# A change to a kernel

A Trainium2 kernel in raw Bass. Each change is traced through the code before it is run; then its result is given, and at the end why.

## The inputs

From the reference program:

~~~python
kernel_name = 'mk_vit_tower_d1_tok_img768_r4_e5d518'
~~~

The reference program's inputs, by name, type and shape:

~~~text
x: float32 [16, 2, 128, 128]
L0_tok_proj_w: float32 [192, 512]
L0_tok_proj_b: float32 [192]
L0_tok_pos_emb: float32 [1, 64, 192]
L0_attn_in_proj_w: float32 [768, 192]
L0_attn_conv_w: float32 [384, 1, 4]
L0_attn_conv_b: float32 [384]
L0_attn_x_proj_w: float32 [80, 384]
L0_attn_dt_proj_w: float32 [384, 48]
L0_attn_dt_proj_b: float32 [384]
L0_attn_A_log: float32 [384, 16]
L0_attn_D: float32 [384]
L0_attn_out_proj_w: float32 [192, 384]
L0_attn_alpha: float32 [384]
L0_attn_feature_gating: float32 [384]
L0_ffn_gate_w: float32 [8, 192]
L0_ffn_w1: float32 [8, 512, 192]
L0_ffn_w2: float32 [8, 192, 512]
L0_ffn_w3: float32 [8, 512, 192]
L0_ffn_ws1: float32 [512, 192]
L0_ffn_ws2: float32 [192, 512]
L0_ffn_ws3: float32 [512, 192]
~~~

## The kernel

This version passes the check below. Parts that the changes do not touch are left out, as marked.

~~~python
import numpy as np
import concourse.bass as bass
import concourse.mybir as mybir
from concourse.alu_op_type import AluOpType as ALU
from contextlib import ExitStack
F32 = mybir.dt.float32
F32R = mybir.dt.float32r
I32 = mybir.dt.int32
U32 = mybir.dt.uint32
ACT = mybir.ActivationFunctionType
AX = mybir.AxisListType
B, C_IN, IMG, PATCH = 16, 2, 128, 16
S = (IMG // PATCH) ** 2
D = 192
DA, DB = 128, D - 128
PD = C_IN * PATCH * PATCH
PK = PD // 128
T = B * S
TT = T // 128
G = 2
GT = T // G
GB = B // G
TPG = TT // G
I = 384
IC = I // 128
N = 16
R = 48
K = 4
NQ = 4
Q = N // NQ
E = 8
HID = 512
# ... lines 33 to 38 stand in the diff
def program(nc, xT_d, projT_d, projb_d, pos_d, inT_d, par_d, xpT_d, dtT_d, outT_d, gateT_d, w13T_d, w2T_d, out_d):
    ctx = ExitStack()
    with ctx:
        def sb(name, shape, dt=F32):
            return ctx.enter_context(nc.sbuf_tensor(name, shape, dt))
# ... lines 44 to 51 stand in the diff
        at = [front_at]
        def place(name, shape, dt=F32):
            size = -(-4 * int(np.prod(shape[1:])) // 32) * 32
            t = nc.alloc_sbuf_tensor_at(name, shape, dt, offset=at[0])
            at[0] += size
            return t
        projT = place("projT", [128, PK, D])
        inTa = place("inTa", [DA, 2 * I])
        inTb = place("inTb", [DB, 2 * I])
# ... lines 61 to 65 left out
        at[0] = front_at
# ... lines 67 to 70 left out
        at[0] = scan_at
# ... lines 72 to 75 left out
        states = place("states", [128, 3, NQ * GT])
        bc = place("bc", [128, 2, 2, NQ, GT])
        assert at[0] <= scan_at + 4 * (E + 1) * W13
        at[0] = scan_at
        w13 = place("w13", [128, E + 1, 3, 2 * HID], F32R)
# ... lines 81 to 84 left out
        gateTa = sb("gateTa", [DA, E])
        gateTb = sb("gateTb", [DB, E])
        w2_at = -(-nc.sbuf_base // 32) * 32
        w2 = sb("w2", [128, E + 1, HC * D])
        ident = sb("ident", [128, 128])
        ones = sb("ones", [128, 128])
        before = sb("before", [128, 128])
        iota_i = sb("iota_i", [128, SLOT_TILES], I32)
        iota = sb("iota", [128, SLOT_TILES])
# ... lines 94 to 100 stand in the diff
        rstd = sb("rstd", [128, TT])
        xnT = sb("xnT", [128, 2, T])
        ssm = sb("ssm", [R + 2 * N, G, GT])
        sg_at = -(-nc.sbuf_base // 32) * 32
        sg = sb("sg", [128, G, IC, GT])
        lg = sb("lg", [128, TT, E])
        sc = sb("sc", [128, TT, E])
        red = sb("red", [128, 4, TT])
# ... lines 109 to 115 stand in the diff
        rank = sb("rank", [128, TT, E])
        cnt = sb("cnt", [128, E])
        gt = sb("gt", [128, E * TT])
        ntile = sb("ntile", [128, E])
        tend = sb("tend", [128, E])
        base = sb("base", [128, E])
# ... lines 122 to 129 stand in the diff
        ysb = sb("ysb", [128, 2, D])
        at[0] = sg_at
        sa = place("sa", [128, 2, HID])
# ... lines 133 to 145 stand in the diff
        def state(r):
            return states[:, r, :]
        ld_x = [sem(f"ld_x{g}") for g in range(G)]
# ... lines 149 to 151 left out
        ld_w2 = sem("ld_w2")
        raw_ld = [sem(f"raw_ld{r}") for r in range(STAGE)]
        high_ok = sem("high_ok")
        low_ok = [sem(f"low_ok{half}") for half in range(2)]
# ... lines 156 to 166 left out
        xnT_ok = sem("xnT_ok")
# ... lines 168 to 184 left out
        u_ok = sem("u_ok")
        decay_free = sem("decay_free")
        state_free = sem("state_free")
        decay_ok = sem("decay_ok")
# ... lines 189 to 191 left out
        y_ok = sem("y_ok")
        op_mm = sem("op_mm")
# ... lines 194 to 199 stand in the diff
        mcum_ok = sem("mcum_ok")
        rank_mm = sem("rank_mm")
# ... lines 202 to 204 left out
        xs_ld = [sem(f"xs_ld{r}") for r in range(2)]
        xs_tr = sem("xs_tr")
# ... lines 207 to 212 left out
        hm_tr = sem("hm_tr")
        hT_ok = sem("hT_ok")
# ... lines 215 to 236 stand in the diff
            act.wait_ge(raw_ld[v % STAGE], raw_count(v))
            act.activation(w13[:, e, 2 * half, :], raw[:, v % STAGE, :], ACT.Copy).then_inc(high_ok, 1)
        def raw_count(v):
            return 16 * sum(1 + HALVES[x][1] for x in range(v % STAGE, v + 1, STAGE))
# ... lines 241 to 246 stand in the diff
        def wait(eng, signal, count):
            if not isinstance(count, int) or count > 0:
                eng.wait_ge(signal, count)
        block = ctx.enter_context(nc.Block())
        def stage_loop(eng, parts, between=None):
            def step(s, r, ends):
# ... lines 253 to 265 stand in the diff
        def _(sp):
            xT_v = xT_d.rearrange("(k p) t -> p k t", p=128)
            sp.dma_start(xT[:, :, 0:GT], xT_v[:, :, 0:GT]).then_inc(ld_x[0], 16)
            sp.dma_start(xT[:, :, GT:T], xT_v[:, :, GT:T]).then_inc(ld_x[1], 16)
            def load_half(v):
                e, half = HALVES[v]
                old = v - STAGE
                wait(sp, low_ok[old % 2], old // 2 + 1)
                if half == 0:
                    sp.dma_start(raw[:, v % STAGE, :], w13T_d[e, 0:DA, :]).then_inc(raw_ld[v % STAGE], 16)
                else:
                    for rows in (slice(0, DB), slice(DB, 128)):
                        sp.dma_start(raw[rows, v % STAGE, :], w13T_d[e, DA:D, :]).then_inc(raw_ld[v % STAGE], 16)
# ... lines 279 to 283 left out
            for g in range(G):
                sp.wait_ge(ssm_ok, g + 1)
# ... lines 286 to 288 left out
                if g == 0:
                    sp.wait_ge(patch_mm, TT)
                    sp.wait_ge(bc_st[0], 32)
                    for r in range(2):
                        load_quad(r, r)
            for e in range(E + 1):
                sp.dma_start(w2[:, e, :].rearrange("p (c d) -> p c d", c=HC),
                             w2T_d[e].rearrange("(c p) d -> p c d", p=128)).then_inc(ld_w2, 16)
            sp.wait_ge(dt_lin, IC * G)
            for v in range(STAGE):
                load_half(v)
            sp.wait_ge(bc_st[1], 32)
            with sp.Fori(0, G * Q // 2 - 1) as zz:
# ... lines 302 to 332 stand in the diff
            chain(pool.tensor_scalar(veps[:, sl], mv[:, sl, 1], EPS, 1.0, ALU.add, ALU.mult))
            pool.tensor_tensor(rstd[:, sl], veps[:, sl], neghalf[:, :], ALU.pow).then_inc(rstd_ok, 1)
        def scan_inputs(pool, g):
            with pool.Fori(0, Q // 2) as jj:
                for r in range(2):
                    pool.wait_ge(bc_ld[r], 32 * (Q // 2) * g + 32 + jj * 32)
                    for i in range(IC):
                        n = r * IC + i
                        pool.wait_ge(state_free, STEPS * g + n + 1 + jj * (2 * IC))
                        pool.tensor_tensor(
                            state(n % 3).rearrange("p (n t) -> p n t", n=NQ),
                            u[:, g, i, :].unsqueeze(1).to_broadcast([128, NQ, GT]),
                            bc[:, r, 0, :, :], ALU.mult).then_inc(dbu_ok, 1)
        @block.gpsimd
        def _(pool):
            link = [0]
            def chain(ins):
                link[0] += 1
                ins.then_inc(pool_c, 1)
                pool.wait_ge(pool_c, link[0])
            chain(pool.memset(ident[:, :], 0.0))
            pool.affine_select(out=ident[:, :], in_=ident[:, :], compare_op=ALU.not_equal, fill=1.0, base=0,
                               pattern=[[-1, 128]], channel_multiplier=1).then_inc(ident_ok, 1)
            pool.memset(neghalf[:, :], -0.5).then_inc(ident_ok, 1)
            chain(pool.memset(before[:, :], 1.0))
            pool.affine_select(out=before[:, :], in_=before[:, :], compare_op=ALU.is_gt, fill=0.0, base=0,
# ... lines 359 to 369 stand in the diff
                    pool.wait_ge(dt_ok, IC * g + i + 1)
# ... lines 371 to 381 stand in the diff
                for k in range(2):
# ... lines 383 to 403 stand in the diff
            def chain(ins):
                link[0] += 1
                ins.then_inc(act_c, 1)
                act.wait_ge(act_c, link[0])
            act.dma_start(projT[:, :, :], projT_d.rearrange("(k p) d -> p k d", p=128)).then_inc(ld_proj, 16)
            act.dma_start(projb[:, :], projb_d.partition_broadcast(128)).then_inc(ld_proj, 16)
            for half in range(2):
                act.dma_start(posb[half * S:(half + 1) * S, :], pos_d).then_inc(ld_proj, 16)
            act.dma_start(inTa[:, :], inT_d[0:DA, :]).then_inc(ld_par, 16)
            act.dma_start(inTb[:, :], inT_d[DA:D, :]).then_inc(ld_par, 16)
            act.dma_start(par[:, :, :], par_d.rearrange("(i p) n -> p i n", p=128)).then_inc(ld_par, 16)
            act.dma_start(xpT[:, :, :], xpT_d.rearrange("(i p) n -> p i n", p=128)).then_inc(ld_mid, 16)
            act.dma_start(dtT[:, :], dtT_d).then_inc(ld_mid, 16)
            act.dma_start(outT[:, :, :], outT_d.rearrange("(i p) n -> p i n", p=128)).then_inc(ld_mid, 16)
# ... lines 418 to 426 stand in the diff
            act.wait_ge(pads_ok, 1)
            for g in range(G):
                transposed_to_sbuf(act, g)
                for m in range(2 * IC):
                    n = 2 * IC * g + m
                    act.wait_ge(in_mm, n + 1)
                    if m < IC:
                        act.activation(hp[:, g, m, :, K - 1:],
                                       ps[:, 4 + n % 4, :].rearrange("p (b s) -> p b s", b=GB),
                                       ACT.Copy).then_inc(hidden_ok, 1)
                    else:
                        act.activation(sg[:, g, m - IC, :], ps[:, 4 + n % 4, :], ACT.Silu).then_inc(hidden_ok, 1)
# ... lines 439 to 456 left out
            for g in range(G):
                act.wait_ge(dt_ok, IC * (g + 1))
                with act.Fori(0, Q // 2) as jj:
                    for n in range(2 * IC):
                        r, i = n // IC, n % IC
                        act.wait_ge(decay_free, STEPS * g + n + 1 + jj * (2 * IC))
                        for q in range(NQ):
                            last = act.activation(
                                decay(n % 2)[:, q, :, 1:],
# ... lines 466 to 476 stand in the diff
                    source = xnT[:, :, 128 * s:128 * (s + 1)]
                else:
                    act.wait_ge(xs_tr, s + (1 - TT))
                    source = ps[:, 4, 0:256].rearrange("p (k n) -> p k n", k=2)
                act.activation(xs_high[:, r, :, :], source, ACT.Copy).then_inc(x_high_ok, 1)
            def silu(s, r):
                act.wait_ge(up_a, s + 1)
                wait(act, hm_ok, s - 1)
                act.activation(sa[:, r, :], ps[:, r, :], ACT.Silu).then_inc(sa_ok, 1)
            def h_copy(s, r):
                act.wait_ge(hm_tr, s + 1)
# ... lines 488 to 503 stand in the diff
            def chain(ins):
                link[0] += 1
                ins.then_inc(dve_c, 1)
                dve.wait_ge(dve_c, link[0])
            def layer_norm(n):
                tiles = range(TPG * (n % G), TPG * (n % G) + TPG)
                for t in tiles:
                    last = dve.bn_stats(stats[:, t, :], h0[:, t, :])
                chain(last)
                for t in tiles:
                    last = dve.bn_aggr(mv[:, t, :], stats[:, t, :])
                last.then_inc(aggr_ok, 1)
            def normed(n):
# ... lines 517 to 523 stand in the diff
            dve.memset(hp[:, :, :, :, 0:K - 1].rearrange("p g i b s -> p (g i b) s"), 0.0).then_inc(pads_ok, 1)
            dve.wait_ge(ld_proj, 64)
            chain(dve.tensor_tensor(posb[:, :], posb[:, :], projb[:, :], ALU.add))
            for g in range(G):
                for t in range(TPG * g, TPG * (g + 1)):
                    dve.wait_ge(patch_mm, t + 1)
                    dve.tensor_tensor(h0[:, t, :], ps[:, t % 2, 0:D], posb[:, :], ALU.add).then_inc(h0_ok, 1)
                if g:
                    normed(0)
                dve.wait_ge(h0_ok, TPG * (g + 1))
# ... lines 534 to 539 left out
            def scan_coefficients(g):
                dve.wait_ge(xp_mm, g + 1)
                dve.tensor_copy(ssm[:, g, :], ps[0:R + 2 * N, 0, :]).then_inc(ssm_ok, 1)
# ... lines 543 to 561 left out
            for i in range(IC):
                dve.tensor_scalar(diagD[:, i, :], ident[:, :], par[:, i, P_D:P_D + 1], None, ALU.mult).then_inc(diag_ok, 1)
            scan_coefficients(1)
            for g in range(G):
                for i in range(IC):
# ... lines 567 to 569 left out
                    end = dt[:, g, i, S - 1::S]
                    dve.tensor_scalar(end, end, par[:, i, P_ALPHA:P_ALPHA + 1], None, ALU.mult).then_inc(dt_ok, 1)
            dve.wait_ge(expA_ok, 1)
            dve.tensor_scalar(negA[:, :, :], negA[:, :, :], -1.0, None, ALU.mult).then_inc(negA_ok, 1)
            for g in range(G):
                with dve.Fori(0, Q // 2) as jj:
                    for n in range(2 * IC):
                        r, i = n // IC, n % IC
                        s = STEPS * g + n
                        dve.wait_ge(decay_ok, s + 1 + jj * (2 * IC))
                        dve.wait_ge(dbu_ok, s + 1 + jj * (2 * IC))
                        dve.tensor_tensor_scan(state(n % 3), decays[:, n % 2, :], state(n % 3), 0.0,
                                               ALU.mult, ALU.add).then_inc(decay_free, 1)
                        dve.wait_ge(decay_free, s + 3 + jj * (2 * IC))
                        dve.tensor_tensor(state(n % 3), state(n % 3),
                                          bc[:, r, 1, :, :].rearrange("p n t -> p (n t)"),
                                          ALU.mult).then_inc(cs_ok, 1)
            dve.wait_ge(hidden_ok, 2 * IC * G)
            for g in range(G):
                dve.wait_ge(state_free, STEPS * (g + 1) + 3)
                for i in range(IC):
                    dve.tensor_tensor(sg[:, g, i, :], ps[:, YBANK[g] + i, :], sg[:, g, i, :], ALU.mult).then_inc(yevac, 1)
                dve.wait_ge(yevac, IC * (g + 1))
                for i in range(IC):
                    end = sg[:, g, i, S - 1::S]
                    dve.tensor_scalar(end, end, par[:, i, P_FG:P_FG + 1], None, ALU.mult).then_inc(y_ok, 1)
            dve.wait_ge(xn_tr, G)
            for g in range(G):
                for t in range(TPG * g, TPG * (g + 1)):
                    dve.wait_ge(op_mm, t + 1)
                    dve.tensor_tensor(h0[:, t, :], ps[:, OBANK[t % 2], 0:D], h0[:, t, :], ALU.add).then_inc(h1_ok, 1)
                if g:
# ... lines 602 to 614 stand in the diff
            def top_two():
                dve.wait_ge(lexp_ok, 1)
                chain(dve.tensor_reduce(red[:, 1, :], sc[:, :, :], AX.X, ALU.add))
                chain(dve.reciprocal(red[:, 1, :], red[:, 1, :]))
                chain(dve.tensor_tensor(sc[:, :, :], sc[:, :, :], over_e(red[:, 1, :]), ALU.mult))
                for t in range(TT):
                    last = dve.max(m8[:, t, :], sc[:, t, :])
                chain(last)
                for t in range(TT):
                    last = dve.max_index(ix[:, t, :], m8[:, t, :], sc[:, t, :])
                chain(last)
            def one_hots():
                for k in range(2):
                    last = dve.tensor_copy(ixf[:, k, :], ix[:, :, k])
                chain(last)
                for k in range(2):
                    last = dve.tensor_tensor(hot[:, k, :, :], iota[:, 0:E].unsqueeze(1).to_broadcast([128, TT, E]),
# ... lines 632 to 634 left out
                chain(dve.tensor_tensor(msum[:, :, :], hot[:, 0, :, :], hot[:, 1, :, :], ALU.add))
                for t in range(TT):
                    ins = dve.tensor_tensor(mcum[:, t + 1, :], mcum[:, t, :], msum[:, t, :], ALU.add)
# ... lines 638 to 640 left out
                        ins.then_inc(mcum_ok, 1)
            def token_weights():
# ... lines 643 to 655 stand in the diff
                chain(dve.tensor_reduce(ntile[:, :], gt_v, AX.X, ALU.add))
# ... lines 657 to 663 stand in the diff
                    last = dve.tensor_tensor(hot[:, k, :, :], hot[:, k, :, :], rank[:, :, :], ALU.mult)
                chain(last)
                chain(dve.tensor_reduce(posf[:, :, :], hot[:, :, :, :], AX.X, ALU.add))
                dve.tensor_copy(pos_i[:, :, :], posf[:, :, :]).then_inc(pos_ok, 1)
# ... lines 668 to 677 stand in the diff
                    source = xnT[:, :, 128 * s:128 * (s + 1)]
                else:
                    source = ps[:, 4, 0:256].rearrange("p (k n) -> p k n", k=2)
                dve.tensor_tensor(xs_low[:, r, :, :], source, xs_high[:, r, :, :].bitcast(F32),
                                  ALU.subtract).then_inc(x_low_ok, 1)
            def gated(s, r):
                dve.wait_ge(up_c, s + 1)
                dve.wait_ge(sa_ok, s + 1)
# ... lines 686 to 714 stand in the diff
                g = n % G
# ... lines 716 to 726 stand in the diff
                if t % TPG == 0:
                    pe.wait_ge(ld_x[t // TPG], 16)
                if t >= 2:
                    pe.wait_ge(h0_ok, t - 1)
                for k in range(PK):
                    last = pe.matmul(ps[:, t % 2, 0:D], xT[:, k, 128 * t:128 * (t + 1)], projT[:, k, :],
                                     start=(k == 0), stop=(k == PK - 1))
                last.then_inc(patch_mm, 1)
            pe.wait_ge(ident_ok, 2)
            for g in range(G):
                transposes(g)
                pe.wait_ge(xnT_ok, 2 * (g + 1))
# ... lines 739 to 750 left out
            pe.wait_ge(xnT_ok, 2 * G)
            for g in range(G):
                pe.wait_ge(h_ok, g + 1)
                for i in range(IC):
                    last = pe.matmul(ps[0:R + 2 * N, 0, :], xpT[:, i, :], h[:, g, i, :], start=(i == 0), stop=(i == IC - 1))
                last.then_inc(xp_mm, 1)
# ... lines 757 to 763 left out
            for g in range(G):
# ... lines 765 to 767 left out
                with pe.Fori(0, Q // 2) as jj:
                    for n in range(2 * IC):
                        pe.wait_ge(cs_ok, STEPS * g + n + 1 + jj * (2 * IC))
                        for q in range(NQ):
                            last = pe.matmul(ps[:, YBANK[g] + n % IC, :], ident[:, :], state(n % 3)[:, q * GT:(q + 1) * GT],
                                             start=False, stop=True, skip_group_check=True)
                        last.then_inc(state_free, 1)
            for t in range(TT):
                g, q = t // TPG, t % TPG
                if q == 0:
                    pe.wait_ge(y_ok, IC * (g + 1))
                if t >= 2:
                    pe.wait_ge(h1_ok, t - 1)
                for i in range(IC):
# ... lines 782 to 796 stand in the diff
                pe.wait_ge(xs_ld[r], s * 8 + (16 - 8 * r - 8 * TT))
# ... lines 798 to 823 stand in the diff
                for c in range(HC):
# ... lines 825 to 854 stand in the diff
           L0_attn_alpha, L0_attn_feature_gating, L0_ffn_gate_w, L0_ffn_w1, L0_ffn_w2, L0_ffn_w3,
           L0_ffn_ws1, L0_ffn_ws2, L0_ffn_ws3):
    import concourse.bacc as bacc
    from concourse.bass_utils import run_bass_kernel_spmd
# ... lines 859 to 866 stand in the diff
        "projT": a(L0_tok_proj_w).T,
        "projb": a(L0_tok_proj_b),
        "pos": a(L0_tok_pos_emb)[0],
        "inT": a(L0_attn_in_proj_w).T,
        "params": np.concatenate([a(L0_attn_conv_w)[:, 0], col(L0_attn_conv_b), col(L0_attn_dt_proj_b),
                                  a(L0_attn_A_log), col(L0_attn_D), col(L0_attn_alpha),
                                  col(L0_attn_feature_gating)], axis=1),
        "xpT": a(L0_attn_x_proj_w).T,
        "dtT": a(L0_attn_dt_proj_w).T,
# ... lines 876 to 882 stand in the diff
    args = [nc.dram_tensor("in_" + n, laid[n].shape, F32, kind="ExternalInput").ap() for n in _ARRAYS]
    out = nc.dram_tensor("out", (T, D), F32, kind="ExternalOutput").ap()
    program(nc, *args, out)
    r = run_bass_kernel_spmd(nc, [{"in_" + n: v for n, v in laid.items()}], core_ids=[0])
    return r.results[0]["out"].reshape(B, S, D)
~~~

## The check

Each version is built for the chip and then run in the instruction-level simulator with its race detector on. The run must end, and the outputs must be finite and agree with the reference within bounds. A version can fail by a data race, a semaphore race, a deadlock, NaN or inf, wrong values, a read of memory that it has not written, or a refusal by the build. The simulator fills memory that was never written with NaN and refuses most reads of bytes that still belong to an earlier tile.

## Change 1, to the kernel above

~~~diff
--- before.py
+++ after.py
@@ -33,6 +33,8 @@
 HC = HID // 128
 SLOT_TILES = 2 * T // 128 + E
 TILES = TT + SLOT_TILES
+ROW = 2 * DA + 4
+FIRST_EXPERT, WEIGHT, TOKEN = 2 * DA, 2 * DA + 1, 2 * DA + 3
 EPS = 1e-5
 PARAMS = K + 1 + 1 + N + 1 + 1 + 1
 P_CW, P_CB, P_DTB, P_A, P_D, P_ALPHA, P_FG = 0, K, K + 1, K + 2, K + 2 + N, K + 3 + N, K + 4 + N
@@ -44,8 +46,8 @@
         def sem(name):
             return ctx.enter_context(nc.semaphore(name))
         bc_d = nc.dram_tensor("bc_scratch", [2, G * N, GT], F32).ap()
-        rows_d = nc.dram_tensor("rows_scratch", [TILES * 128, 2 * DA], F32).ap()
-        y_d = nc.dram_tensor("y_scratch", [TILES * 128, D], F32).ap()
+        rows_d = nc.dram_tensor("rows_scratch", [SLOT_TILES * 128, ROW], F32).ap()
+        sum_d = nc.dram_tensor("sum_scratch", [T + 128, D], F32).ap()
         STAGE = 3
         front_at = -(-nc.sbuf_base // 32) * 32
         sb("front_memory", [128, 3584])
@@ -94,7 +96,7 @@
         steps = sb("steps", [128, TT])
         neghalf = sb("neghalf", [128, TPG])
         h0 = sb("h0", [128, TT, D])
-        xn = sb("xn", [128, TT, 2 * DA])
+        xn = sb("xn", [128, TT, ROW])
         stats = sb("stats", [128, TT, 6])
         mv = sb("mv", [128, TT, 2])
         veps = sb("veps", [128, TT])
@@ -109,7 +111,6 @@
         m8 = sb("m8", [128, TT, 8])
         ix = sb("ix", [128, TT, 8], U32)
         ixf = sb("ixf", [128, 2, TT])
-        wk = sb("wk", [128, 2, TT])
         hot = sb("hot", [128, 2, TT, E])
         msum = sb("msum", [128, TT, E])
         mcum = sb("mcum", [128, TT + 1, E])
@@ -122,8 +123,14 @@
         posf = sb("posf", [128, 2, TT])
         pos_i = sb("pos_i", [128, 2, TT], I32)
         tcmp = sb("tcmp", [128, SLOT_TILES, E])
-        tef = sb("tef", [128, TILES])
-        te = sb("te", [128, TILES], I32)
+        tef = sb("tef", [128, SLOT_TILES])
+        te = sb("te", [128, SLOT_TILES], I32)
+        token_i = sb("token_i", [128, TT + 1], I32)
+        info = sb("info", [128, SLOT_TILES, ROW - 2 * DA])
+        chosen = sb("chosen", [128, 2, SLOT_TILES])
+        weight = sb("weight", [128, SLOT_TILES])
+        token = sb("token", [128, SLOT_TILES], I32)
+        token_r = sb("token_r", [128, 2], I32)
         xs = sb("xs", [128, 2, 2 * DA])
         xs_high = sb("xs_high", [128, 2, 2, 128], F32R)
         xs_low = sb("xs_low", [128, 2, 2, 128], F32R)
@@ -133,13 +140,10 @@
         hm = place("hm", [128, 2, HID])
         hT = place("hT", [128, 2, HC, 128])
         assert at[0] <= sg_at + 4 * G * IC * GT
-        at[0] = w2_at
-        yg = [place(f"yg{k}", [128, TT, D])[:, :, :] for k in range(3)]
-        assert at[0] <= w2_at + 4 * (E + 1) * HC * D
         xT = bc[:, :, :, :, :].rearrange("p a b q t -> p (a b q t)")[:, 0:PK * T].rearrange("p (k t) -> p k t", k=PK)
         hp = decays[:, :, :].rearrange("p r n -> p (r n)")[:, 0:G * IC * GB * (S + K - 1)].rearrange(
             "p (g i b s) -> p g i b s", g=G, i=IC, b=GB)
-        zeros = states[:, 0, 0:4 * 2 * DA]
+        zeros = states[:, 0, 0:4 * ROW].rearrange("p (s d) -> p s d", s=4)
         ps = ctx.enter_context(nc.psum_tensor("ps", [128, 8, 512], F32))
         def decay(r):
             return decays[:, r, :].rearrange("p (n b s) -> p n b s", n=NQ, b=GB)
@@ -194,6 +198,7 @@
         h1_ok = sem("h1_ok")
         zero_ok = sem("zero_ok")
         zero_st = sem("zero_st")
+        ids_ok = sem("ids_ok")
         lg_mm = sem("lg_mm")
         lmax_ok = sem("lmax_ok")
         lexp_ok = sem("lexp_ok")
@@ -215,22 +220,23 @@
         down_mm = sem("down_mm")
         ysb_ok = sem("ysb_ok")
         y_st = [sem(f"y_st{r}") for r in range(2)]
-        sh_ld = sem("sh_ld")
-        gat_ld = sem("gat_ld")
-        fin_ok = sem("fin_ok")
+        info_ld = sem("info_ld")
+        slots_ok = sem("slots_ok")
+        token_ok = sem("token_ok")
+        add_start = sem("add_start")
+        sum_st = sem("sum_st")
         out_st = sem("out_st")
         STEPS = Q * IC
         YBANK = (4, 1)
         OBANK = (0, 7)
-        RANKS = 256
         rows_v = rows_d.rearrange("(s p) d -> s p d", p=128)
-        y_v = y_d.rearrange("(s p) d -> s p d", p=128)
-        out_v = out_d.rearrange("(s p) d -> s p d", p=128)
-        HALVES = [(e, half) for e in (E, *range(E)) for half in range(2)]
+        sum_v = sum_d.rearrange("(s p) d -> s p d", p=128)
+        HALVES = [(e, half) for e in range(E + 1) for half in range(2)]
         FIRST = 4
-        BEFORE_SCATTER = 10
+        FIRST_LATE = 0
+        BEFORE_SCATTER = 8
         def halves_at(s):
-            first = FIRST + 2 * (s + 1)
+            first = FIRST + 2 * (s - FIRST_LATE)
             return range(max(first, FIRST), min(first + 2, len(HALVES)))
         def high_part(act, v):
             e, half = HALVES[v]
@@ -241,6 +247,7 @@
         def low_part(eng, v):
             e, half = HALVES[v]
             eng.wait_ge(high_ok, v + 1)
+            wait(eng, low_ok[half], v // 2)
             rows = slice(DB * half, 128)
             eng.tensor_tensor(w13[rows, e, 1 + half, :], raw[rows, v % STAGE, :],
                               w13[rows, e, 2 * half, :].bitcast(F32), ALU.subtract).then_inc(low_ok[half], 1)
@@ -253,13 +260,13 @@
                 for lag, part in parts:
                     if not ends or 0 <= s + lag < TILES:
                         part(s + lag, (r + lag) % 2)
-            for s in range(-2, TT):
+            for s in range(-2, TT + 2):
                 if between:
                     between(s)
                 step(s, s % 2, True)
-            with eng.Fori(0, (TILES - TT - 2) // 2) as j:
+            with eng.Fori(0, (TILES - TT - 4) // 2) as j:
                 for r in range(2):
-                    step(j * 2 + (r + TT), r, False)
+                    step(j * 2 + (r + TT + 2), r, False)
             for s in range(TILES - 2, TILES + 1):
                 step(s, s % 2, True)
         @block.sync
@@ -302,31 +309,33 @@
                 for r in range(2):
                     sp.wait_ge(cs_ok, zz * (2 * IC) + IC * (r + 1))
                     load_quad(zz * 2 + (r + 2), r)
-            for v in range(STAGE, len(HALVES)):
+            for v in range(STAGE, halves_at(FIRST_LATE).stop):
                 load_half(v)
             def load_rows(n, r):
-                wait(sp, xs_tr, n - 1 - TT)
-                sp.dma_start(xs[:, r, :], rows_v[n]).then_inc(xs_ld[r], 16)
-            def store_result(n, r):
+                wait(sp, xs_tr, n - 1)
+                sp.dma_start(xs[:, r, :], rows_v[n][:, 0:2 * DA]).then_inc(xs_ld[r], 16)
+            def store_shared(n):
                 sp.wait_ge(ysb_ok, n + 1)
-                sp.dma_start(y_v[n], ysb[:, r, :]).then_inc(y_st[r], 16)
-            AHEAD = 4
-            for n in range(TT - AHEAD):
-                store_result(n, n % 2)
+                sp.dma_start(sum_v[n], ysb[:, n % 2, :]).then_inc(y_st[n % 2], 16)
+            EARLY = TT // 2 + 1
+            for n in range(EARLY):
+                for v in halves_at(n + FIRST_LATE + 1):
+                    load_half(v)
+                store_shared(n)
+            for v in range(halves_at(EARLY + FIRST_LATE).stop, len(HALVES)):
+                load_half(v)
             sp.wait_ge(scat_st, 16 * 2 * TT)
-            for n in range(TT, TT + 2):
-                load_rows(n, n % 2)
-                store_result(n - AHEAD, n % 2)
+            for n in range(2):
+                load_rows(n, n)
+            sp.dma_start(info[:, :, :], rows_v[:, :, 2 * DA:].rearrange("s p d -> p s d")).then_inc(info_ld, 16)
+            for n in range(EARLY, TT):
+                store_shared(n)
             with sp.Fori(0, SLOT_TILES // 2 - 1) as j:
                 for r in range(2):
-                    load_rows(j * 2 + (r + TT + 2), r)
-                    store_result(j * 2 + (r + TT + 2 - AHEAD), r)
-            for n in range(TILES - AHEAD, TILES):
-                store_result(n, n % 2)
-            for r in range(2):
-                sp.wait_ge(y_st[r], 16 * TT // 2)
-            sp.dma_start(yg[2], y_v[0:TT].rearrange("s p d -> p s d")).then_inc(sh_ld, 16)
-            sp.wait_ge(sh_ld, 16)
+                    load_rows(j * 2 + (r + 2), r)
+            sp.wait_ge(sum_st, 16 * (1 + SLOT_TILES))
+            sp.dma_start(out_d, sum_d[0:T, :]).then_inc(out_st, 16)
+            sp.wait_ge(out_st, 16)
         def inverse_deviation(pool, chain, n):
             pool.wait_ge(aggr_ok, n + 1)
             sl = slice(TPG * (n % G), TPG * (n % G) + TPG)
@@ -359,11 +368,15 @@
                                pattern=[[1, 128]], channel_multiplier=-1).then_inc(consts_ok, 1)
             pool.memset(ones[:, :], 1.0).then_inc(consts_ok, 1)
             pool.iota(iota_i[:, :], pattern=[[1, SLOT_TILES]], base=0, channel_multiplier=0).then_inc(consts_ok, 1)
-            pool.memset(zeros[:, :], 0.0).then_inc(zero_ok, 1)
+            chain(pool.iota(token_i[:, :], pattern=[[128, TT + 1]], base=0, channel_multiplier=1))
+            pool.tensor_copy(xn[:, :, TOKEN], token_i[:, 0:TT]).then_inc(ids_ok, 1)
+            chain(pool.memset(zeros[:, :, :], 0.0))
+            pool.tensor_copy(zeros[:, :, TOKEN], token_i[:, TT:TT + 1].to_broadcast([128, 4])).then_inc(zero_ok, 1)
             pool.wait_ge(ident_ok, 2)
             for g in range(G):
                 inverse_deviation(pool, chain, g)
             pool.wait_ge(zero_st, 16 * (SLOT_TILES // 4))
+            pool.wait_ge(sum_st, 16)
             pool.sem_inc(state_free, 3)
             for g in range(G):
                 for i in range(IC):
@@ -371,11 +384,13 @@
                     pool.tensor_tensor(u[:, g, i, :], dt[:, g, i, :], h[:, g, i, :], ALU.mult).then_inc(u_ok, 1)
                 pool.wait_ge(u_ok, IC * (g + 1))
                 scan_inputs(pool, g)
-            pool.wait_ge(state_free, G * STEPS + 3)
-            low_part(pool, 0)
+            for v in range(FIRST):
+                wait(pool, low_ok[(v - 1) % 2], (v + 1) // 2)
+                low_part(pool, v)
+            pool.wait_ge(low_ok[1], FIRST // 2)
             for g in range(G):
                 inverse_deviation(pool, chain, G + g)
-            for v in range(2, BEFORE_SCATTER, 2):
+            for v in range(FIRST, BEFORE_SCATTER, 2):
                 low_part(pool, v)
             pool.wait_ge(pos_ok, 1)
             for t in range(TT):
@@ -383,21 +398,29 @@
                     pool.indirect_dma_start(
                         out=rows_d, out_offset=bass.IndirectOffsetOnAxis(ap=pos_i[:, k, t:t + 1], axis=0),
                         in_=xn[:, t, :], in_offset=None).then_inc(scat_st, 16)
-            for v in range(BEFORE_SCATTER, len(HALVES), 2):
-                low_part(pool, v)
+            def add_result(n, s, r):
+                pool.tensor_copy(token_r[:, r:r + 1], token[:, n]).then_inc(token_ok, 1)
+                pool.wait_ge(ysb_ok, s + 1)
+                pool.wait_ge(sum_st, s * 16 + 16 * (1 - TT))
+                pool.wait_ge(token_ok, s + (1 - TT))
+                pool.sem_inc(add_start, 1)
+                pool.indirect_dma_start(
+                    out=sum_d, out_offset=bass.IndirectOffsetOnAxis(ap=token_r[:, r:r + 1], axis=0),
+                    in_=ysb[:, r, :], in_offset=None, compute_op=ALU.add).then_inc(sum_st, 16)
+            pool.wait_ge(slots_ok, 1)
             for r in range(2):
-                pool.wait_ge(y_st[r], 16 * (TILES // 2))
-            for t in range(TT):
-                for k in range(2):
-                    pool.indirect_dma_start(
-                        out=yg[k][:, t, :], out_offset=None, in_=y_d,
-                        in_offset=bass.IndirectOffsetOnAxis(ap=pos_i[:, k, t:t + 1], axis=0)).then_inc(gat_ld, 16)
+                pool.wait_ge(y_st[r], 16 * TT // 2)
+            with pool.Fori(0, SLOT_TILES // 2) as j:
+                for r in range(2):
+                    add_result(bass.ds(j * 2 + r, 1), j * 2 + (r + TT), r)
         def transposed_to_sbuf(act, n):
             g = n % G
             act.wait_ge(xn_tr, n + 1)
-            end = DB if n < G else 128
-            act.activation(xnT[:, 0, g * GT:(g + 1) * GT], ps[:, 2, :], ACT.Copy).then_inc(xnT_ok, 1)
-            act.activation(xnT[0:end, 1, g * GT:(g + 1) * GT], ps[0:end, 3, :], ACT.Copy).then_inc(xnT_ok, 1)
+            bank, end = (2, DB) if n < G else (4, 128)
+            act.activation(xnT[:, 0, g * GT:(g + 1) * GT], ps[:, bank, :], ACT.Copy).then_inc(xnT_ok, 1)
+            act.activation(xnT[0:end, 1, g * GT:(g + 1) * GT], ps[0:end, bank + 1, :], ACT.Copy).then_inc(xnT_ok, 1)
+            if n >= G:
+                act.wait_ge(xnT_ok, 2 * (n + 1))
         @block.scalar
         def _(act):
             link = [0]
@@ -418,9 +441,9 @@
             act.dma_start(gateTa[:, :], gateT_d[0:DA, :]).then_inc(ld_mid, 16)
             act.dma_start(gateTb[:, :], gateT_d[DA:D, :]).then_inc(ld_mid, 16)
             act.wait_ge(zero_ok, 1)
-            for z in range(SLOT_TILES // 4):
-                act.dma_start(rows_v[TT + 4 * z:TT + 4 * z + 4].rearrange("s p d -> p s d"),
-                              zeros[:, :].rearrange("p (s d) -> p s d", s=4)).then_inc(zero_st, 16)
+            for z in range(0, SLOT_TILES, 4):
+                act.dma_start(rows_v[z:z + 4].rearrange("s p d -> p s d"), zeros[:, :, :]).then_inc(zero_st, 16)
+            act.dma_start(sum_v[TT], zeros[:, 0, 0:D]).then_inc(sum_st, 16)
             def conv_silu(g):
                 act.wait_ge(conv_ok, g + 1)
                 act.activation(h[:, g, :, :], u[:, g, :, :], ACT.Silu).then_inc(h_ok, 1)
@@ -466,11 +489,12 @@
                                 dt[:, g, i, :].rearrange("p (b s) -> p b s", b=GB)[:, :, 1:], ACT.Exp,
                                 scale=negA[:, i, :].rearrange("p (j r q) -> p j r q", r=2, q=NQ)[:, jj, r, q:q + 1])
                         last.then_inc(decay_ok, 1)
-            act.wait_ge(state_free, G * STEPS + 3)
+            act.wait_ge(u_ok, IC * G)
+            act.wait_ge(decay_ok, G * STEPS)
+            act.wait_ge(state_free, STEPS + 3 + 1)
             for v in range(FIRST):
                 high_part(act, v)
-            for g in range(G):
-                transposed_to_sbuf(act, G + g)
+            transposed_to_sbuf(act, G)
             def x_high(s, r):
                 wait(act, up_c, s - 1)
                 if isinstance(s, int) and s < TT:
@@ -488,16 +512,15 @@
                 act.activation(hT[:, r, :, :], ps[:, 5, :].rearrange("p (c n) -> p c n", c=HC),
                                ACT.Copy).then_inc(hT_ok, 1)
             def between(s):
-                if s == -1:
+                if s == FIRST_LATE:
+                    act.wait_ge(state_free, G * STEPS + 3)
+                if s == 0:
+                    transposed_to_sbuf(act, G + 1)
                     act.wait_ge(lmax_ok, 1)
                     act.activation(sc[:, :, :], lg[:, :, :], ACT.Exp).then_inc(lexp_ok, 1)
                 for v in halves_at(s):
                     high_part(act, v)
-            stage_loop(act, [(2, x_high), (1, silu), (0, h_copy)], between)
-            for t in range(TT):
-                act.wait_ge(fin_ok, t + 1)
-                act.dma_start(out_v[t], h0[:, t, :]).then_inc(out_st, 16)
-            act.wait_ge(out_st, 16 * TT)
+            stage_loop(act, [(1, silu), (2, x_high), (0, h_copy)], between)
         @block.vector
         def _(dve):
             link = [0]
@@ -517,7 +540,7 @@
                 dve.wait_ge(rstd_ok, n + 1)
                 for t in range(TPG * (n % G), TPG * (n % G) + TPG):
                     if n >= G:
-                        dve.tensor_scalar(xn[:, t, D:], h0[:, t, DA:], mv[:, t, 0:1], rstd[:, t:t + 1],
+                        dve.tensor_scalar(xn[:, t, D:2 * DA], h0[:, t, DA:], mv[:, t, 0:1], rstd[:, t:t + 1],
                                           ALU.subtract, ALU.mult)
                     dve.tensor_scalar(xn[:, t, 0:D], h0[:, t, :], mv[:, t, 0:1], rstd[:, t:t + 1],
                                       ALU.subtract, ALU.mult).then_inc(xn_ok, 1)
@@ -602,13 +625,12 @@
                     normed(G)
                 dve.wait_ge(h1_ok, TPG * (g + 1))
                 layer_norm(G + g)
-            normed(G + 1)
-            for v in range(1, FIRST, 2):
-                low_part(dve, v)
             def over_e(ap):
                 return ap.unsqueeze(2).to_broadcast([128, TT, E])
+            def second_rows():
+                normed(G + 1)
             def shifted_logits():
-                dve.wait_ge(lg_mm, 1)
+                dve.wait_ge(lg_mm, G)
                 chain(dve.tensor_copy(lg[:, :, :], ps[:, 7, 0:TT * E].rearrange("p (t e) -> p t e", t=TT)))
                 chain(dve.tensor_reduce(red[:, 0, :], lg[:, :, :], AX.X, ALU.max))
                 dve.tensor_tensor(lg[:, :, :], lg[:, :, :], over_e(red[:, 0, :]), ALU.subtract).then_inc(lmax_ok, 1)
@@ -643,13 +665,15 @@
                 chain(dve.tensor_tensor(red[:, 2, :], m8[:, :, 0], m8[:, :, 1], ALU.add))
                 chain(dve.tensor_scalar(red[:, 2, :], red[:, 2, :], 1e-20, None, ALU.add))
                 chain(dve.reciprocal(red[:, 2, :], red[:, 2, :]))
+                dve.wait_ge(ids_ok, 1)
+                dve.tensor_copy(xn[:, :, FIRST_EXPERT], ixf[:, 0, :])
                 for k in range(2):
-                    last = dve.tensor_tensor(wk[:, k, :], m8[:, :, k], red[:, 2, :], ALU.mult)
+                    last = dve.tensor_tensor(xn[:, :, WEIGHT + k], m8[:, :, k], red[:, 2, :], ALU.mult)
                 chain(last)
             def tile_counts():
                 dve.wait_ge(rank_mm, 1)
-                dve.tensor_copy(rank[:, :, :], ps[:, 7, RANKS:RANKS + TT * E].rearrange("p (t e) -> p t e", t=TT))
-                chain(dve.tensor_copy(cnt[:, :], ps[:, 7, RANKS + TT * E:RANKS + (TT + 1) * E]))
+                dve.tensor_copy(rank[:, :, :], ps[:, 4, 0:TT * E].rearrange("p (t e) -> p t e", t=TT))
+                chain(dve.tensor_copy(cnt[:, :], ps[:, 4, TT * E:(TT + 1) * E]))
                 gt_v = gt[:, :].rearrange("p (e k) -> p e k", k=TT)
                 chain(dve.tensor_tensor(gt_v, cnt[:, :].unsqueeze(2).to_broadcast([128, E, TT]),
                                         steps[:, :].unsqueeze(1).to_broadcast([128, E, TT]), ALU.is_gt))
@@ -657,7 +681,7 @@
                 chain(dve.tensor_tensor_scan(tend[:, :], ones[:, 0:E], ntile[:, :], 0.0, ALU.mult, ALU.add))
                 chain(dve.tensor_tensor(base[:, :], tend[:, :], ntile[:, :], ALU.subtract))
             def slots():
-                chain(dve.tensor_scalar(base[:, :], base[:, :], float(TT), 128.0, ALU.add, ALU.mult))
+                chain(dve.tensor_scalar(base[:, :], base[:, :], 128.0, None, ALU.mult))
                 chain(dve.tensor_tensor(rank[:, :, :], rank[:, :, :],
                                         base[:, :].unsqueeze(1).to_broadcast([128, TT, E]), ALU.add))
                 for k in range(2):
@@ -668,10 +692,22 @@
             def tile_experts():
                 chain(dve.tensor_tensor(tcmp[:, :, :], iota[:, :].unsqueeze(2).to_broadcast([128, SLOT_TILES, E]),
                                         tend[:, :].unsqueeze(1).to_broadcast([128, SLOT_TILES, E]), ALU.is_ge))
-                dve.memset(tef[:, 0:TT], float(E))
-                chain(dve.tensor_reduce(tef[:, TT:], tcmp[:, :, :], AX.X, ALU.add))
-                chain(dve.tensor_scalar(tef[:, TT:], tef[:, TT:], float(E - 1), None, ALU.min))
+                chain(dve.tensor_reduce(tef[:, :], tcmp[:, :, :], AX.X, ALU.add))
+                chain(dve.tensor_scalar(tef[:, :], tef[:, :], float(E - 1), None, ALU.min))
                 dve.tensor_copy(te[:, :], tef[:, :]).then_inc(te_ok, 1)
+            def slot_weights():
+                dve.wait_ge(info_ld, 16)
+                dve.tensor_copy(token[:, :], info[:, :, TOKEN - 2 * DA])
+                for k, same in enumerate((ALU.is_equal, ALU.not_equal)):
+                    last = dve.tensor_tensor(chosen[:, k, :], info[:, :, FIRST_EXPERT - 2 * DA], tef[:, :], same)
+                chain(last)
+                for k in range(2):
+                    last = dve.tensor_tensor(chosen[:, k, :], chosen[:, k, :], info[:, :, WEIGHT + k - 2 * DA], ALU.mult)
+                chain(last)
+                dve.tensor_tensor(weight[:, :], chosen[:, 0, :], chosen[:, 1, :], ALU.add).then_inc(slots_ok, 1)
+                dve.wait_ge(slots_ok, 1)
+                for r in range(2):
+                    dve.wait_ge(y_st[r], 16 * TT // 2)
             def x_low(s, r):
                 dve.wait_ge(x_high_ok, s + 1)
                 if isinstance(s, int) and s < TT:
@@ -686,29 +722,23 @@
                 dve.tensor_tensor(hm[:, r, :], ps[:, 2 + r, :], sa[:, r, :], ALU.mult).then_inc(hm_ok, 1)
             def result(s, r):
                 dve.wait_ge(down_mm, s + 1)
-                if isinstance(s, int):
+                if isinstance(s, int) and s < TT:
                     wait(dve, y_st[r], 16 * (s // 2))
-                else:
-                    dve.wait_ge(y_st[r], s * 8 - 8 * r)
-                dve.tensor_copy(ysb[:, r, :], ps[:, 6 + r, 0:D]).then_inc(ysb_ok, 1)
+                    dve.tensor_tensor(ysb[:, r, :], ps[:, 6 + r, 0:D], h0[:, s, :], ALU.add).then_inc(ysb_ok, 1)
+                    return
+                if not isinstance(s, int) or s >= TT + 2:
+                    dve.wait_ge(sum_st, s * 16 + 16 * -TT)
+                n = slice(s - TT, s - TT + 1) if isinstance(s, int) else bass.ds(s + -TT, 1)
+                dve.tensor_tensor(ysb[:, r, :], ps[:, 6 + r, 0:D], weight[:, n].to_broadcast([128, D]),
+                                  ALU.mult).then_inc(ysb_ok, 1)
             def between(s):
-                for stage in {-2: (shifted_logits,), -1: (top_two,), 0: (one_hots,), 1: (token_weights, tile_counts),
-                              2: (slots,), 3: (tile_experts,)}.get(s, ()):
+                for stage in {-1: (second_rows,), 0: (shifted_logits, top_two), 1: (one_hots,), 2: (token_weights, tile_counts),
+                              3: (slots,), 4: (tile_experts,), TT + 1: (slot_weights,)}.get(s, ()):
                     stage()
                 for v in halves_at(s):
-                    if v % 2:
+                    if v % 2 or v >= BEFORE_SCATTER:
                         low_part(dve, v)
-            stage_loop(dve, [(2, x_low), (1, gated), (-1, result)], between)
-            dve.wait_ge(sh_ld, 16)
-            chain(dve.tensor_tensor(h0[:, :, :], h0[:, :, :], yg[2], ALU.add))
-            dve.wait_ge(gat_ld, 16 * 2 * TT)
-            for t in range(TT):
-                last = dve.scalar_tensor_tensor(h0[:, t, :], yg[0][:, t, :], wk[:, 0, t:t + 1], h0[:, t, :],
-                                                ALU.mult, ALU.add)
-            chain(last)
-            for t in range(TT):
-                dve.scalar_tensor_tensor(h0[:, t, :], yg[1][:, t, :], wk[:, 1, t:t + 1], h0[:, t, :],
-                                         ALU.mult, ALU.add).then_inc(fin_ok, 1)
+            stage_loop(dve, [(1, gated), (2, x_low), (-1, result)], between)
         @block.tensor
         def _(pe):
             def transposes(n):
@@ -716,11 +746,11 @@
                 pe.wait_ge(xn_ok, TPG * (n + 1))
                 if n:
                     pe.wait_ge(xnT_ok, 2 * n)
+                bank, end = (2, DB) if n < G else (4, 128)
                 for q in range(TPG):
                     t = TPG * g + q
-                    pe.transpose(ps[:, 2, 128 * q:128 * (q + 1)], xn[:, t, 0:DA], ident[:, :])
-                    end = DB if n < G else 128
-                    last = pe.transpose(ps[0:end, 3, 128 * q:128 * (q + 1)], xn[:, t, DA:DA + end], ident[:, :])
+                    pe.transpose(ps[:, bank, 128 * q:128 * (q + 1)], xn[:, t, 0:DA], ident[:, :])
+                    last = pe.transpose(ps[0:end, bank + 1, 128 * q:128 * (q + 1)], xn[:, t, DA:DA + end], ident[:, :])
                 last.then_inc(xn_tr, 1)
             pe.wait_ge(ld_proj, 64)
             for t in range(TT):
@@ -782,15 +812,15 @@
                     last = pe.matmul(ps[:, OBANK[t % 2], 0:D], sg[:, g, i, 128 * q:128 * (q + 1)], outT[:, i, :],
                                      start=(i == 0), stop=(i == IC - 1))
                 last.then_inc(op_mm, 1)
-            for g in range(G):
+            pe.wait_ge(h1_ok, TT)
+            def rows_and_logits(g):
                 transposes(G + g)
-            pe.wait_ge(h1_ok, TT)
-            pe.wait_ge(xnT_ok, 4 * G)
-            for t in range(TT):
-                o = ps[:, 7, t * E:(t + 1) * E]
-                pe.matmul(o, xnT[:, 0, 128 * t:128 * (t + 1)], gateTa[:, :], start=True, stop=False)
-                last = pe.matmul(o, xnT[0:DB, 1, 128 * t:128 * (t + 1)], gateTb[:, :], start=False, stop=True)
-            last.then_inc(lg_mm, 1)
+                pe.wait_ge(xnT_ok, 2 * (G + g + 1))
+                for t in range(TPG * g, TPG * (g + 1)):
+                    o = ps[:, 7, t * E:(t + 1) * E]
+                    pe.matmul(o, xnT[:, 0, 128 * t:128 * (t + 1)], gateTa[:, :], start=True, stop=False)
+                    last = pe.matmul(o, xnT[0:DB, 1, 128 * t:128 * (t + 1)], gateTb[:, :], start=False, stop=True)
+                last.then_inc(lg_mm, 1)
             def x_transposes(s, r):
                 if isinstance(s, int) and s < TT:
                     return
@@ -798,26 +828,25 @@
                 pe.wait_ge(x_low_ok, s)
                 pe.transpose(ps[:, 4, 0:128], xs[:, r, 0:DA], ident[:, :])
                 pe.transpose(ps[:, 4, 128:256], xs[:, r, DA:], ident[:, :]).then_inc(xs_tr, 1)
-            routed = [False]
-            def expert(s):
-                if not routed[0]:
-                    return E
-                return pe.value_load(te[0:1, s:s + 1] if isinstance(s, int) else te[0:1, bass.ds(s, 1)],
-                                     min_val=0, max_val=E)
+            def expert(weights, s):
+                if isinstance(s, int) and s < TT:
+                    return weights[:, 0]
+                n = slice(s - TT, s - TT + 1) if isinstance(s, int) else bass.ds(s + -TT, 1)
+                return weights[:, 1:E + 1][:, pe.value_load(te[0:1, n], min_val=0, max_val=E - 1)]
             def up(s, r):
-                e = expert(s)
+                we = expert(w13, s)
                 pe.wait_ge(x_low_ok, s + 1)
                 wait(pe, hm_ok, s - 1)
                 high, low = xs_high[:, r, :, :], xs_low[:, r, :, :]
                 for c, done in ((0, up_a), (1, up_c)):
                     o = ps[:, 2 * c + r, :]
-                    wh, wl, we = (w13[:, e, k, c * HID:(c + 1) * HID] for k in range(3))
+                    wh, wl, ends = (we[:, k, c * HID:(c + 1) * HID] for k in range(3))
                     pe.matmul(o, high[:, 0, :], wh, start=True, stop=False)
                     pe.matmul(o, high[:, 0, :], wl, start=False, stop=False)
                     pe.matmul(o, low[:, 0, :], wh, start=False, stop=False)
                     pe.matmul(o, low[:, 0, :], wl, start=False, stop=False)
-                    pe.matmul(o, high[:, 1, :], we, start=False, stop=False)
-                    pe.matmul(o, low[:, 1, :], we, start=False, stop=True).then_inc(done, 1)
+                    pe.matmul(o, high[:, 1, :], ends, start=False, stop=False)
+                    pe.matmul(o, low[:, 1, :], ends, start=False, stop=True).then_inc(done, 1)
             def h_transposes(s, r):
                 pe.wait_ge(hm_ok, s + 1)
                 wait(pe, hT_ok, s)
@@ -825,30 +854,33 @@
                     last = pe.transpose(ps[:, 5, 128 * c:128 * (c + 1)], hm[:, r, 128 * c:128 * (c + 1)], ident[:, :])
                 last.then_inc(hm_tr, 1)
             def down(s, r):
-                e = expert(s)
+                we = expert(w2, s)
                 pe.wait_ge(hT_ok, s + 1)
                 wait(pe, ysb_ok, s - 1)
                 for c in range(HC):
-                    last = pe.matmul(ps[:, 6 + r, 0:D], hT[:, r, c, :], w2[:, e, c * D:(c + 1) * D],
+                    last = pe.matmul(ps[:, 6 + r, 0:D], hT[:, r, c, :], we[:, c * D:(c + 1) * D],
                                      start=(c == 0), stop=(c == HC - 1))
                 last.then_inc(down_mm, 1)
             def between(s):
-                if s == 1:
+                if s == -2:
+                    rows_and_logits(0)
+                    pe.wait_ge(ld_w2, 16 * (E + 1))
+                    for half in range(2):
+                        pe.wait_ge(low_ok[half], 1)
+                if s == 0:
+                    rows_and_logits(1)
+                if s == 2:
                     pe.wait_ge(mcum_ok, 1)
                     pe.wait_ge(consts_ok, 3)
-                    o = ps[:, 7, RANKS:RANKS + (TT + 1) * E]
+                    o = ps[:, 4, 0:(TT + 1) * E]
                     pe.matmul(o, ones[:, :], mcum[:, :, :].rearrange("p t e -> p (t e)"), start=True, stop=True)
                     pe.matmul(o[:, 0:TT * E], before[:, :], msum[:, :, :].rearrange("p t e -> p (t e)"),
                               start=False, stop=True, skip_group_check=True).then_inc(rank_mm, 1)
-                if s == TT - 2:
+                if s == TT - 1:
                     pe.wait_ge(te_ok, 1)
                     for half in range(2):
                         pe.wait_ge(low_ok[half], E + 1)
-                    routed[0] = True
-            pe.wait_ge(ld_w2, 16 * (E + 1))
-            for half in range(2):
-                pe.wait_ge(low_ok[half], 1)
-            stage_loop(pe, [(2, x_transposes), (1, up), (0, h_transposes), (-1, down)], between)
+            stage_loop(pe, [(1, up), (2, x_transposes), (0, h_transposes), (-1, down)], between)
 _ARRAYS = ("xT", "projT", "projb", "pos", "inT", "params", "xpT", "dtT", "outT", "gateT", "w13T", "w2T")
 def kernel(x, L0_tok_proj_w, L0_tok_proj_b, L0_tok_pos_emb, L0_attn_in_proj_w, L0_attn_conv_w, L0_attn_conv_b,
            L0_attn_x_proj_w, L0_attn_dt_proj_w, L0_attn_dt_proj_b, L0_attn_A_log, L0_attn_D, L0_attn_out_proj_w,
@@ -859,8 +891,8 @@
     a = np.asarray
     col = lambda v: a(v).reshape(I, 1)
     side = IMG // PATCH
-    w1 = np.concatenate([a(L0_ffn_w1), a(L0_ffn_ws1)[None]]).transpose(0, 2, 1)
-    w3 = np.concatenate([a(L0_ffn_w3), a(L0_ffn_ws3)[None]]).transpose(0, 2, 1)
+    w1 = np.concatenate([a(L0_ffn_ws1)[None], a(L0_ffn_w1)]).transpose(0, 2, 1)
+    w3 = np.concatenate([a(L0_ffn_ws3)[None], a(L0_ffn_w3)]).transpose(0, 2, 1)
     laid = {
         "xT": (a(x).reshape(B, C_IN, side, PATCH, side, PATCH).transpose(0, 1, 2, 4, 3, 5)
                .reshape(T, PD).T),
@@ -876,7 +908,7 @@
         "outT": a(L0_attn_out_proj_w).T,
         "gateT": a(L0_ffn_gate_w).T,
         "w13T": np.concatenate([w1, w3], axis=2),
-        "w2T": np.concatenate([a(L0_ffn_w2), a(L0_ffn_ws2)[None]]).transpose(0, 2, 1),
+        "w2T": np.concatenate([a(L0_ffn_ws2)[None], a(L0_ffn_w2)]).transpose(0, 2, 1),
     }
     laid = {n: np.ascontiguousarray(v) for n, v in laid.items()}
     nc = bacc.Bacc("TRN2", target_bir_lowering=False, num_devices=1)
~~~

### Trace

1. The diff, hunk by hunk.
 - Constants: `ROW` = 260, with columns 256 to 259 for first expert, two weights and token. `rows_d` becomes [24*128, 260]; `sum_d` [1152, 192] replaces `y_d`.
 - SBUF: `xn` widens to ROW; `wk` and `yg` go; `tef`/`te` shrink to 24; `token_i`, `info`, `chosen`, `weight`, `token`, `token_r` are added; `zeros` becomes [128, 4, 260].
 - Semaphores: `ids_ok`, `info_ld`, `slots_ok`, `token_ok`, `add_start`, `sum_st` are added.
 - `HALVES` starts with expert 0 (shared); `halves_at` and `low_part` change.
 - `stage_loop`: static s = -2..9, Fori s = 10..29, tail 30..32.
 - Sync engine: load, store and row-load order is rewritten.
 - GpSimd: token ids, early low parts, accumulating scatters into `sum_d`.
 - ScalarE: zero stores, early `high_part`, transposes through banks 4 and 5, new part order.
 - VectorE: `normed` width, row columns, `slot_weights`, new `result`, final sums removed.
 - TensorE: logits per group, rank in bank 4, `expert` slices, new part order.
 - Host: shared weights are concatenated first.

2. Sizes: T = 1024, TT = 8, SLOT_TILES = 24, TILES = 32. Fori trips are (32-8-4)/2 = 10, so s runs 10..29, and 30, 31, 32 follow. Parity holds because TT+2 is even. `HALVES` has 18 entries, and `halves_at(0)` = {4,5}, `halves_at(6)` = {16,17}, `halves_at(7)` empty.

3. Do all halves get a low part? GpSimd does 0..3, then 4 and 6. VectorE does odd v plus v >= 8: 5, 7, 8..17. Each is done once. For v = 8, `wait(eng, low_ok[half], v // 2)` wants 4, which 0, 2, 4, 6 supply. This closes.

4. Can the weight loads stall? Sync loads 0..2, then 3..5, which wait for low 0, 1, 2, all on GpSimd. Loads 6 and 7 wait for low 3 and 4; high 4 is in ScalarE's between(0), with raw 4 already loaded. At n = 4, loads 14 and 15 follow `store_shared(3)`, which needs `result(3)` at VectorE step 4; they are used at between(5). Loads 16 and 17 follow `store_shared(4)`, met at step 5, and are used at between(6). This closes.

5. Does early `high_part` overwrite live scan data? ScalarE waits `u_ok` 6, all decays, and `state_free` >= STEPS+4. That covers reads of `dt` and `h`, but not of `u[:, 1]`. The placements that decide what lies under `w13` experts 0 and 1 are left out (lines 72-75). Nothing is concluded.

6. Bank 7: do logits collide with `down(1)`? `down(1)` waits `hT_ok` >= 2, hence `hm_ok` >= 2, hence `gated(1)` at VectorE step 0, after `shifted_logits` has chained its bank 7 copy. Bank 4: rank is read at between(2), and `x_transposes(8)` waits `x_low_ok` >= 8, later on VectorE. Both close. PSUM on the Trainium skill's page must be guarded by bank, and these waits do that.

7. Token columns. `token_i[p, t]` = 128t + p; padding rows carry 1024 + p, below 1152. One expert's tile holds a token once, so indices in one accumulating DMA are unique. Zero rows give weight 0. `info` takes [128, 24, 4] from `rows_v[:, :, 256:]`, after `scat_st` reaches 256. Writers precede readers.

8. Accumulation order. `sum_st` starts with 16 from the zero store. `add_result` for s = 8 waits 128 - 112 = 16, for s = 9 waits 32, so one add is in flight at a time, as the skill's DMA page demands for accumulates on the same bytes. The last wait of 16*25 matches 1 + 24 DMAs. `result(10)` waits 160 - 128 = 32, the first add. This closes.

9. Sync row loads and shared stores around the switch to routed tiles. EARLY = 8//2 + 1 = 5, so stores 0..4 come first. The order after that is: wait `scat_st`, `load_rows(0)`, `load_rows(1)`, the `info` load, then `for n in range(EARLY, TT): store_shared(n)` for 5, 6, 7, and only then the Fori whose first trip issues `load_rows(2)`.
 Question: does any of stores 5..7 need a row that is loaded only afterwards?

10. VectorE's parts are `[(1, gated), (2, x_low), (-1, result)]`, in that order inside a step.
 - Step 6: gated(7), x_low(8), result(5). x_low(8) needs row load 0, issued. Store 5 is met.
 - Step 7: gated(8), x_low(9), result(6). x_low(9) needs row load 1, issued. Store 6 is met.
 - Step 8: gated(9), x_low(10), result(7).
 `store_shared(7)` runs `sp.wait_ge(ysb_ok, n + 1)`, that is 8. The only increments of `ysb_ok` are in `result`, so the eighth is `result(7)`, after `x_low(10)` in VectorE's queue.

11. What `x_low(10)` needs: `dve.wait_ge(x_high_ok, s + 1)` = 11, so ScalarE's `x_high(10)`. That runs `act.wait_ge(xs_tr, s + (1 - TT))` = 3, so TensorE's third `x_transposes`, tile 10. That runs `pe.wait_ge(xs_ld[r], s * 8 + (16 - 8 * r - 8 * TT))` with s = 10, r = 0: 80 + 16 - 64 = 32. `xs_ld[0]` holds 16 from `load_rows(0)`; the next 16 come from `load_rows(2)`.
 `load_rows(2)` stands in the sync queue behind `store_shared(7)`. The cycle is sync store 7 → result(7) → x_low(10) → x_high(10) → x_transposes(10) → load_rows(2) → sync store 7.

12. Can the cycle be broken? Step 8 is static and its guard `0 <= s + lag < TILES` keeps all three parts. `load_rows` is issued by no other engine. The removed code issued each load before a store four tiles behind (`AHEAD = 4`), so load 10 preceded store 6; the new order drops that. No line breaks the cycle, on any schedule.

13. Remaining places. `weights[:, 1:E + 1][:, value]` indexes an AP by a register, as `negA...[:, jj, r, q:q+1]` does; TensorE waits `te_ok` at between(7), before up(8). `result` takes one PSUM and one SBUF input, which is legal. GpSimd touches no PSUM. `token_r` is rewritten only after the add two before it completed, by the previous `sum_st` wait.

14. Weighing. The only open doubt besides is step 5, resting on unseen placements. The cycle of steps 10 and 11 is certain in count and order: five shared stores early are one too few, because store 7 precedes row load 2. The forecast is that the run stops with the sync engine waiting for `ysb_ok` 8, VectorE for `x_high_ok` 11, ScalarE for `xs_tr` 3 and TensorE for `xs_ld[0]` 32.

Verdict before the run: it deadlocks (chance of passing: 4 in 100).

### Result

The version deadlocked.

~~~text
DeadlockException: Deadlock detected!
simulate(): machine quiescent with 8 timeline(s) still parked — deadlock:
  Core 0: SP waits for DVE, DVE waits for ACT, ACT waits for PE, PE waits for SP.
  The program has branches, so an instruction said to be still to come may never run.
  Core 0: SP is stuck at I-197 (DMACopy, kernel.py:319): ysb_ok (Sem176) is 7 and must be >= 8. DVE I-1666 (TensorTensor, kernel.py:727) would add 1, but comes 2 instructions after I-1663, where DVE is stuck; 6 more instructions would add to it.
  Core 0: DVE is stuck at I-1663 (TensorTensor, kernel.py:717): x_high_ok (Sem167) is 10 and must be >= 11. ACT I-1079 (Activation, kernel.py:505) would add 1, but ACT is stuck at it; 3 more instructions would add to it.
  Core 0: ACT is stuck at I-1079 (Activation, kernel.py:505): xs_tr (Sem166) is 2 and must be >= 3. PE I-2395 (Matmult, kernel.py:830) would add 1, but comes 2 instructions after I-2393, where PE is stuck; 3 more instructions would add to it.
  Core 0: PE is stuck at I-2393 (EventSemaphore, just before kernel.py:829): xs_ld0 (Sem164) is 16 and must be >= 32. SP I-214 (DMACopy, kernel.py:316) would add 16, but comes 5 instructions after I-197, where SP is stuck.
  Core 0: PL is stuck at I-430 (EventSemaphore, just after kernel.py:398): slots_ok (Sem180) is 0 and must be >= 1. DVE I-1675 (TensorTensor, kernel.py:707) would add 1, but comes 8 instructions after I-1663, where DVE is stuck.
~~~

## Trying a fix

Steps 9 to 11 found it: SP at `store_shared(7)` needs `ysb_ok` 8 and has 7, while PE needs `xs_ld0` 32 from row load 2 behind that store. Row load 2 must precede store 7; raising `EARLY` by one would still leave it behind.

~~~diff
--- before.py
+++ after.py
@@ -329,9 +329,12 @@
                 load_rows(n, n)
             sp.dma_start(info[:, :, :], rows_v[:, :, 2 * DA:].rearrange("s p d -> p s d")).then_inc(info_ld, 16)
-            for n in range(EARLY, TT):
+            for n in range(EARLY, TT - 1):
                 store_shared(n)
-            with sp.Fori(0, SLOT_TILES // 2 - 1) as j:
+            for n in range(2, 4):
+                load_rows(n, n % 2)
+            store_shared(TT - 1)
+            with sp.Fori(0, SLOT_TILES // 2 - 2) as j:
                 for r in range(2):
-                    load_rows(j * 2 + (r + 2), r)
+                    load_rows(j * 2 + (r + 4), r)
             sp.wait_ge(sum_st, 16 * (1 + SLOT_TILES))
             sp.dma_start(out_d, sum_d[0:T, :]).then_inc(out_st, 16)
~~~

Stores 5 and 6 need results of steps 6 and 7. Loads 2 and 3 need `xs_tr` 1 and 2, which TensorE supplies in steps 6 and 7, so store 7 follows without a cycle and precedes the `y_st` waits of `slot_weights`. Ten loop trips load rows 4 to 23. The main risk is a fault in the accumulating adds or the final copy, which the deadlock kept from running. Chance of passing: 77 in 100.

The patched version stopped with an error in the simulator.

~~~text
RuntimeError: Attempt to update semaphore #183 sum_st in software dma but it must start at 0 and instead its value is 16
~~~

### A second try, on top of the first

The first deadlock is gone: GpSimd passed `slots_ok`, where it stood parked, and reached its first add, so a fault that the deadlock hid now shows. The message says that `sum_st` must be 0 when a software DMA first updates it, but it is 16. ScalarE's `act.dma_start(sum_v[TT], ...)`, a line of the change, added those 16. The Trainium skill's page "DMA: Bandwidth & Descriptors" asks the same of a DMA semaphore's first use. This repair leaves `sum_st` to the adds. The padding store can count on `zero_st`, whose other six increments GpSimd already awaits, making 16 * 7. Every count of `sum_st` then drops by 16: `result(10)` needs 16, the final copy 16 * 24. In `add_result` the wait moves behind its DMA, which keeps one add in flight and avoids a count of 0. `scat_st` has only software increments.

~~~diff
--- before.py
+++ after.py
@@ -337,5 +337,5 @@
                 for r in range(2):
                     load_rows(j * 2 + (r + 4), r)
-            sp.wait_ge(sum_st, 16 * (1 + SLOT_TILES))
+            sp.wait_ge(sum_st, 16 * SLOT_TILES)
             sp.dma_start(out_d, sum_d[0:T, :]).then_inc(out_st, 16)
             sp.wait_ge(out_st, 16)
@@ -379,6 +379,5 @@
             for g in range(G):
                 inverse_deviation(pool, chain, g)
-            pool.wait_ge(zero_st, 16 * (SLOT_TILES // 4))
-            pool.wait_ge(sum_st, 16)
+            pool.wait_ge(zero_st, 16 * (SLOT_TILES // 4 + 1))
             pool.sem_inc(state_free, 3)
             for g in range(G):
@@ -405,5 +404,4 @@
                 pool.tensor_copy(token_r[:, r:r + 1], token[:, n]).then_inc(token_ok, 1)
                 pool.wait_ge(ysb_ok, s + 1)
-                pool.wait_ge(sum_st, s * 16 + 16 * (1 - TT))
                 pool.wait_ge(token_ok, s + (1 - TT))
                 pool.sem_inc(add_start, 1)
@@ -411,4 +409,5 @@
                     out=sum_d, out_offset=bass.IndirectOffsetOnAxis(ap=token_r[:, r:r + 1], axis=0),
                     in_=ysb[:, r, :], in_offset=None, compute_op=ALU.add).then_inc(sum_st, 16)
+                pool.wait_ge(sum_st, s * 16 + 16 * (1 - TT))
             pool.wait_ge(slots_ok, 1)
             for r in range(2):
@@ -447,5 +446,5 @@
             for z in range(0, SLOT_TILES, 4):
                 act.dma_start(rows_v[z:z + 4].rearrange("s p d -> p s d"), zeros[:, :, :]).then_inc(zero_st, 16)
-            act.dma_start(sum_v[TT], zeros[:, 0, 0:D]).then_inc(sum_st, 16)
+            act.dma_start(sum_v[TT], zeros[:, 0, 0:D]).then_inc(zero_st, 16)
             def conv_silu(g):
                 act.wait_ge(conv_ok, g + 1)
@@ -731,5 +730,5 @@
                     return
                 if not isinstance(s, int) or s >= TT + 2:
-                    dve.wait_ge(sum_st, s * 16 + 16 * -TT)
+                    dve.wait_ge(sum_st, s * 16 + 16 * (-1 - TT))
                 n = slice(s - TT, s - TT + 1) if isinstance(s, int) else bass.ds(s + -TT, 1)
                 dve.tensor_tensor(ysb[:, r, :], ps[:, 6 + r, 0:D], weight[:, n].to_broadcast([128, D]),
~~~

`sum_st` now starts at 0 and only GpSimd's adds raise it. After the add of tile s it stands at 16 * (s - 7), which is the count waited for; tile 31 gives 384, the final count. `result(31)` needs 352, met by the add of tile 29. Remaining risks are a left-out use of `zero_st`, which is unlikely, and wrong values or a race in the adds, which have not yet run. Chance of passing: 82 in 100.

The patched version passed the check.

The passing run confirms that both faults are gone: moving row loads 2 and 3 ends the ring, and `sum_st` is left to the adds. It was not run on a chip. The patch cures both. The wait moved in `add_result` was not tested alone, and it gives up the overlap of an add with the next `token_r` copy. "Every count of `sum_st` then drops by 16" is false: that wait keeps `s * 16 + 16 * (1 - TT)`.

## Why change 1 failed

Waits in one engine's program are met in order, and the code puts four of them in a ring. Before the change each row load stood ahead of a store four tiles behind, so the load of tile 10 preceded store 6. The ring depends on no simulator rule, so a chip would hang too (not run).

The second rule concerns a semaphore's first use by a software DMA: it must then be 0. The Trainium skill's DMA page gives it, and the simulator enforces it. The change let ScalarE's zero store raise `sum_st` before GpSimd's first add. The old kernel kept the semaphores of its indirect DMAs, `scat_st` and `gat_ld`, to GpSimd alone.

The trace in hindsight. Steps 9 to 12 decided the deadlock, and step 14 forecast every wait of the ring.

Step 14 is false in "five shared stores early are one too few". With six early, stores 6 and 7 would still precede `load_rows(2)`; with eight, store 7 would precede every row load. No value of `EARLY` breaks the ring; load 2 must come before store 7.

Step 8 is false in "This closes". Its sums are right, but it notes that "`sum_st` starts with 16 from the zero store" and does not ask whether a software DMA may begin there. The deadlock hid that fault until the second run. Step 14 also errs in naming step 5 as the only open doubt besides.

Step 5 rested on left-out placements. The patched version keeps that early `high_part` and passed with the race detector on.

To carry over. When a change reorders loads and stores on one DMA-issuing queue of a software pipeline, take each store's wait, list what the computing engine does before the instruction that meets it, and check that every load this needs stands earlier in the queue. Check also that a semaphore which a software DMA raises is 0 at its first use.
